# A change to a kernel

A Trainium2 kernel in raw Bass. Each change is traced through the code before it is run; then its result is given, and at the end why.

## The inputs

From the reference program:

~~~python
kernel_name = 'mk_xattn_seq_d2_seqx_r4_78b9ad'
~~~

The reference program's inputs, by name, type and shape:

~~~text
x: float32 [16, 128, 512]
ctx_2048: float32 [16, 128, 512]
L0_xattn_ln1_w: float32 [512]
L0_xattn_ln1_b: float32 [512]
L0_xattn_ln2_w: float32 [512]
L0_xattn_ln2_b: float32 [512]
L0_xattn_maa_x: float32 [512]
L0_xattn_maa_w1: float32 [512, 160]
L0_xattn_maa_w2: float32 [5, 32, 512]
L0_xattn_maa_stack: float32 [5, 512]
L0_xattn_time_decay: float32 [512]
L0_xattn_decay_w1: float32 [512, 64]
L0_xattn_decay_w2: float32 [64, 512]
L0_xattn_faaaa: float32 [32, 16]
L0_xattn_Wr: float32 [512, 512]
L0_xattn_Wk: float32 [512, 512]
L0_xattn_Wv: float32 [512, 512]
L0_xattn_Wg: float32 [512, 512]
L0_xattn_Wo: float32 [512, 512]
L0_xattn_gn_w: float32 [512]
L0_xattn_gn_b: float32 [512]
L0_xattn_ffn_maa_k: float32 [512]
L0_xattn_ffn_maa_r: float32 [512]
L0_xattn_ffn_Wk: float32 [512, 512]
L0_xattn_ffn_Wr: float32 [512, 512]
L0_xattn_ffn_Wv: float32 [512, 512]
L1_xattn_ln1_scale: float32 [512]
L1_xattn_ln1_offset: float32 [512]
L1_xattn_wq1: float32 [512, 2048]
L1_xattn_bq1: float32 [2048]
L1_xattn_wk1: float32 [512, 2048]
L1_xattn_bk1: float32 [2048]
L1_xattn_wv1: float32 [512, 2048]
L1_xattn_bv1: float32 [2048]
L1_xattn_wo1: float32 [2048, 512]
L1_xattn_bo1: float32 [512]
L1_xattn_bias_k1: float32 [1, 1, 16, 128]
L1_xattn_bias_v1: float32 [1, 1, 16, 128]
L1_xattn_ln2_scale: float32 [512]
L1_xattn_ln2_offset: float32 [512]
L1_xattn_wq2: float32 [512, 2048]
L1_xattn_bq2: float32 [2048]
L1_xattn_wk2: float32 [512, 2048]
L1_xattn_bk2: float32 [2048]
L1_xattn_wv2: float32 [512, 2048]
L1_xattn_bv2: float32 [2048]
L1_xattn_wo2: float32 [2048, 512]
L1_xattn_bo2: float32 [512]
L1_xattn_bias_k2: float32 [1, 1, 16, 128]
L1_xattn_bias_v2: float32 [1, 1, 16, 128]
L1_xattn_ln_mlp_scale: float32 [512]
L1_xattn_ln_mlp_offset: float32 [512]
L1_xattn_w_fc1: float32 [512, 2048]
L1_xattn_b_fc1: float32 [2048]
L1_xattn_w_fc2: float32 [2048, 512]
L1_xattn_b_fc2: float32 [512]
~~~

## The kernel

This version passes the check below. Parts that the changes do not touch are left out, as marked.

~~~python
import math
from contextlib import ExitStack
import numpy as np
import concourse.bass as bass
from concourse import mybir
ALU = mybir.AluOpType
ACT = mybir.ActivationFunctionType
AX = mybir.AxisListType.X
F32 = mybir.dt.float32
FR = mybir.dt.float32r
P = 128
B, L, E = 16, 128, 512
EC = E // P
NQ = B // 4
QT = 4 * L
HS = 16
EPS = 1e-5
NH, KD = 16, 128
F = 2048
SCALE = float(KD) ** -0.5
LORA = 32
# ... lines 22 to 24 left out
VEC = {n: i * EC for i, n in enumerate(VEC_NAMES)}
NV = len(VEC_NAMES) * EC
class Steps:
    def __init__(self, engine, sem, base=0):
        self.engine, self.sem, self.base, self.n = engine, sem, base, 0
    def link(self, instruction):
        self.n += 1
        instruction.then_inc(self.sem, 1)
        self.engine.wait_ge(self.sem, self.base + self.n)
# ... lines 34 to 37 left out
def layernorm_stats(v, x4, stats, mv, rstd, bn_done, stats_ready, n, steps=4):
# ... lines 39 to 43 left out
        ins = v.bn_aggr(mv[:, b, :], stats[:, b, :])
    ins.then_inc(stats_ready, 1)
def layernorm_dve(v, x4, xn4, stats, mv, std, rstd, bn_done, stats_ready, std_ready, xn0_ready, n, link):
    layernorm_stats(v, x4, stats, mv, rstd, bn_done, stats_ready, n)
    v.wait_ge(std_ready, n + 1)
    link(v.reciprocal(rstd[:, :], std[:, :]))
    for b in range(4):
        v.tensor_scalar(xn4[:, b, :], x4[:, b, :], mv[:, b, 0:1], rstd[:, b:b + 1], ALU.subtract,
                        ALU.mult).then_inc(xn0_ready, 1)
def time_mix(nc, io, x2, common):
    MIX = [None, 1, 2, 0, 3, 4]
    STEPS = 32
    with ExitStack() as ctx:
        def sb(n, s, d=F32):
            return ctx.enter_context(nc.sbuf_tensor("tm_" + n, s, d))
# ... lines 59 to 63 left out
        def ps(n, s):
            return ctx.enter_context(nc.psum_tensor("tm_" + n, s, F32))
        def sem(n):
            return ctx.enter_context(nc.semaphore("tm_" + n))
        vec, ident, eps, xq, xres, raw = [common[n] for n in ("vec", "ident", "eps", "xq", "xres", "raw")]
# ... lines 69 to 85 left out
        stats = sb("stats", [P, 4, 6])
        mv = sb("mv", [P, 4, 2])
        std = sb("std", [P, 4])
        rstd = sb("rstd", [P, 4])
# ... lines 90 to 112 left out
        first_in, const_in = sem("first_in"), sem("const_in")
        wv_in, wkr_in, spread_in, late_in = sem("wv_in"), sem("wkr_in"), sem("spread_in"), sem("late_in")
        w_hi_ready, w_ready = sem("w_hi_ready"), sem("w_ready")
        x_in = [sem("x_in%d" % b) for b in range(2)]
        s0_in, res_in, res_added = sem("s0_in"), sem("res_in"), sem("res_added")
        x2_out, cm_first_in = common["x2_out"], common["cm_first_in"]
        ready, pad_ready = sem("ready"), sem("pad_ready")
        ln_step, stats_ready, std_ready, xn0_ready = sem("ln_step"), sem("stats_ready"), sem("std_ready"), sem("xn0_ready")
        xnT_full, xn_ready, sx_ready = sem("xnT_full"), sem("xn_ready"), sem("sx_ready")
# ... lines 122 to 149 left out
        FIRST = (("vec", vec), ("ident", ident), ("prev1", prev), ("lora1", lora1), ("dec1", dec1))
        N_FIRST = 16 * len(FIRST)
# ... lines 152 to 156 left out
        def _(sp):
            def load_x(q, b):
                sp.dma_start(xq[:, b, :], io["x"][bass.ds(q * 4 + b, 1)].rearrange("a t e -> (a t) e")).then_inc(x_in[b // 3], 16)
            for b in range(4):
                load_x(0, b)
            for name, tile in FIRST:
                sp.dma_start(tile[:], io[name]).then_inc(first_in, 16)
            sp.dma_start(wv[:], io["l0w"][0]).then_inc(wv_in, 16)
            sp.dma_start(raw_lora2, io["lora2r"][:, 0:4, :]).then_inc(spread_in, 16)
            sp.dma_start(raw_lora2_last, io["lora2r"][:, 4:5, :]).then_inc(spread_in, 16)
            for name, tile in CONSTS:
                sp.dma_start(tile[:], io[name]).then_inc(const_in, 16)
            def store(q):
                sp.wait_ge(res_added, q * 4 + 4)
                sp.dma_start(x2[bass.ds(q * 4, 4)].rearrange("b t e -> t b e"), xres[:]).then_inc(x2_out, 16)
            def load_rows(q):
                sp.wait_ge(xn0_ready, q * 4)
# ... lines 174 to 185 left out
            for q in range(NQ):
                sp.wait_ge(x2_out, q * 16 + 16)
                sp.dma_start(xres[:], io["x"][bass.ds(q * 4, 4)].rearrange("b t e -> t b e")).then_inc(res_in, 16)
                if q < NQ - 2:
                    load_rows(q + 2)
                if q < NQ - 1:
# ... lines 192 to 198 stand in the diff
                sp.dma_start((wv, wk, wr)[w], io["l0w"][5 + w]).then_inc(cm_first_in, 16)
            store(NQ - 1)
        @block.gpsimd
        def _(gp):
            gp.memset(eps[:], EPS).then_inc(ready, 1)
# ... lines 204 to 209 left out
            def receptance_key(q, f):
# ... lines 211 to 218 left out
                gp.tensor_tensor(quad3(h5[:]), quad3(rr[:, f, :]), kk[:, f, :, 1:L + 1], ALU.mult).then_inc(rk_ready, 1)
            def value_lo(q, c):
                gp.wait_ge(v_hi_ready, q * 3 + c)
                gp.tensor_tensor(quad3(v_lo[:, c % 2, :]), vv[:, c, :, 0:L], quad3(v_hi[:, c % 2, :]), ALU.subtract).then_inc(v_split_ready, 1)
            def bonus(q, f):
# ... lines 224 to 226 left out
                gp.tensor_tensor(quad3(bb[:, f % 2, :]), quad3(ew[:]), vv[:, f, :, 1:L + 1], ALU.mult).then_inc(bonus_used, 1)
            def gate_mix(q, c):
                gp.wait_ge(xg_mixed, q * 4 + (c + 1))
                gp.tensor_tensor(xg[:, c, :], xg[:, c, :], sx[:, c, :], ALU.mult).then_inc(xg_ready, 1)
                gp.wait_ge(xg_ready, q * 8 + (2 * c + 1))
                gp.tensor_tensor(quad3(xg[:, c, :]), quad3(xg[:, c, :]), xn[:, c, :, 1:L + 1], ALU.add).then_inc(xg_ready, 1)
            def add_bonus(q, f):
                gp.wait_ge(att_ready, q * 4 + (f + 1))
                gp.wait_ge(bonus_used, q * 8 + (f * 2 + 2 if f < 3 else 6))
                gp.tensor_tensor(h5[:], h5[:], bb[:, f % 2, :], ALU.add).then_inc(bonus_used, 1)
            gp.wait_ge(w_ready, 1)
            gp.memset(wd[:], 0.0).then_inc(ready, 1)
# ... lines 239 to 274 left out
        def _(act):
            def roots(q):
                act.wait_ge(stats_ready, q + 1)
                act.activation(std[:, :], mv[:, :, 1], ACT.Sqrt, bias=eps[:]).then_inc(std_ready, 1)
            def norm_apply(q, b):
                if b == 0:
                    act.wait_ge(ln_step, q * 6 + 6)
                act.activation(xa[:, b, :], xq[:, b, :], ACT.Identity, bias=shiftb[:, b:b + 1],
                               scale=rstd[:, b:b + 1]).then_inc(xn0_ready, 1)
            def normalised(q, c):
                act.wait_ge(xnT_full, q * 4 + (c + 1))
                act.activation(xn[:, c, :, 1:L + 1], quad3(xnT[c]), ACT.Identity,
                               bias=vec[:, VEC["ln1_b"] + c:VEC["ln1_b"] + c + 1],
# ... lines 288 to 319 left out
            def body(q, first, last=False):
# ... lines 321 to 372 left out
                if first:
                    act.wait_ge(const_in, N_CONST)
# ... lines 375 to 377 left out
                for t in range(STEPS):
# ... lines 379 to 383 left out
                    for f in range(EC):
# ... lines 385 to 401 left out
                        if not last and t == (20, 22, 24, 28)[f]:
                            norm_apply(q + 1, f)
                    if not last and t == 15:
                        roots(q + 1)
            def joint(q):
# ... lines 407 to 410 left out
                attended(q, 3)
                square(q, 3)
                deviation(q, 3)
# ... lines 414 to 419 stand in the diff
            roots(0)
            for b in range(4):
                norm_apply(0, b)
            act.wait_ge(first_in, N_FIRST)
# ... lines 424 to 428 left out
            with act.Fori(1, NQ - 1) as q:
                body(q, False)
                joint(q)
            body(NQ - 1, False, True)
            closing(NQ - 1)
        @block.vector
        def _(v):
            def norm_stats(q, b):
                if b == 0:
                    v.wait_ge(x_in[0], q * 48 + 48)
                elif b == 3:
                    v.wait_ge(x_in[1], q * 16 + 16)
                v.bn_stats(stats[:, b, :], xq[:, b, :]).then_inc(ln_step, 1)
            def norm_gather(q):
                v.wait_ge(ln_step, q * 6 + 4)
                v.memset(rstd[:, :], 1.0)
                for b in range(4):
                    ins = v.bn_aggr(mv[:, b, :], stats[:, b, :])
                ins.then_inc(stats_ready, 1)
            def norm_scale(q):
                v.wait_ge(std_ready, q + 1)
                v.reciprocal(rstd[:, :], std[:, :]).then_inc(ln_step, 1)
            def norm_shift(q):
                v.wait_ge(ln_step, q * 6 + 5)
                v.scalar_tensor_tensor(out=shiftb[:, :], in0=mv[:, :, 0], scalar=-1.0, in1=rstd[:, :],
                                       op0=ALU.mult, op1=ALU.mult).then_inc(ln_step, 1)
            def shift(q):
# ... lines 456 to 459 left out
                for c in range(EC):
                    v.wait_ge(xn_ready, q * 4 + (c + 1))
                    v.tensor_tensor(quad3(sx[:, c, :]), xn[:, c, :, 0:L], xn[:, c, :, 1:L + 1], ALU.subtract).then_inc(sx_ready, 1)
# ... lines 463 to 489 left out
            def gated(q, f):
# ... lines 491 to 493 left out
                b_ = VEC["gn_b"] + f
# ... lines 495 to 503 left out
            def body(q, first, last=False):
# ... lines 505 to 513 left out
                for t in range(STEPS):
# ... lines 515 to 520 left out
                    v.tensor_tensor(pair4, pair4, kk[:, g:g + 1, :, 0:L].broadcast_to([P, 2, 4, L]), ALU.mult).then_inc(scanned, 1)
# ... lines 522 to 524 left out
                    for d in range(2):
                        v.tensor_tensor_scan(state[t % 2][:, d, :], wd[:, g].rearrange("p b t -> p (b t)"), pair[:, d, :], 0.0,
                                             ALU.mult, ALU.add).then_inc(scanned, 1)
# ... lines 528 to 536 left out
            def joint(q):
                more = q + 2 < NQ
                if more:
                    norm_stats(q + 2, 0)
                    norm_stats(q + 2, 1)
# ... lines 542 to 545 left out
                if more:
                    norm_stats(q + 2, 2)
                    norm_stats(q + 2, 3)
                    norm_gather(q + 2)
# ... lines 550 to 554 left out
                    mix(q + 1, 1, c)
                mixes(q + 1, 2)
                for c in range(EC):
# ... lines 558 to 565 stand in the diff
            v.memset(std[:], 1.0)
            for b in range(4):
                norm_stats(0, b)
            norm_gather(0)
            norm_scale(0)
            norm_shift(0)
            v.wait_ge(first_in, N_FIRST)
            shift(0)
            v.wait_ge(const_in, N_CONST)
            for f in range(EC):
                u = VEC["faaaa"] + f
                v.tensor_scalar(head_sum_u[:, f, :], head_sum[:], vec[:, u:u + 1], None, ALU.mult)
# ... lines 578 to 580 left out
            v.tensor_tensor(lora2p[32:64, 0:4, :], raw_lora2[32:64], lora2p[32:64, 0:4, :], ALU.subtract)
            v.tensor_tensor(lora2p[32:64, 4:5, :], raw_lora2_last[32:64], lora2p[32:64, 4:5, :], ALU.subtract).then_inc(w_ready, 1)
# ... lines 583 to 587 left out
            for q in range(1, NQ - 1):
# ... lines 589 to 593 left out
        def _(pe):
# ... lines 595 to 603 left out
            def transposes(q, c):
                pe.wait_ge(xn0_ready, q * 4 + 4)
# ... lines 606 to 608 left out
            def lora(q, k, c):
                pe.wait_ge(xf_ready, q * 20 + (c + 1))
                rows = (P, LORA)[k]
# ... lines 612 to 885 left out
            pe.wait_ge(first_in, N_FIRST)
# ... lines 887 to 894 left out
def channel_mix(nc, io, x2, x3, common, early):
    with ExitStack() as ctx:
        def sb(n, s, d=F32):
            return ctx.enter_context(nc.sbuf_tensor("cm_" + n, s, d))
        def ps(n, s):
            return ctx.enter_context(nc.psum_tensor("cm_" + n, s, F32))
        def sem(n):
            return ctx.enter_context(nc.semaphore("cm_" + n))
        vec, ident, eps, prev, xq, xres = [common[n] for n in ("vec", "ident", "eps", "prev0", "xq", "xres")]
        gate, relu, gy = [common["raw"][:, j * EC:(j + 1) * EC, :] for j in range(3)]
# ... lines 905 to 907 left out
        stats = sb("stats", [P, 4, 6])
        mv = sb("mv", [P, 4, 2])
        std = sb("std", [P, 4])
        rstd = sb("rstd", [P, 4])
        lnx = sb("lnx", [P, 4, E])
# ... lines 913 to 916 left out
        x_lo = [sb("xk_lo", [P, EC, QT], FR), sb("xr_lo", [P, EC, QT], FR)]
        k2_hi = sb("k2_hi", [P, EC, QT], FR)
        k2_lo = sb("k2_lo", [P, EC, QT], FR)
# ... lines 920 to 926 stand in the diff
        ln_step, xnT_full, xn_ready, prev_ready = sem("ln_step"), sem("xnT_full"), sem("xn_ready"), sem("prev_ready")
        sx_ready, xf_ready, hi_ready, split_ready = sem("sx_ready"), sem("xf_ready"), sem("hi_ready"), sem("split_ready")
        k_full, r_full, y_full, relu_ready = sem("k_full"), sem("r_full"), sem("y_full"), sem("relu_ready")
# ... lines 930 to 933 left out
        @block.sync
        def _(sp):
# ... lines 936 to 946 stand in the diff
                    sp.dma_start(early["sv"][:], io["wv"][0]).then_inc(early["wv_in"], 16)
                    sp.dma_start(early["hv"][:], io["head_vec"]).then_inc(early["const_in"], 16)
# ... lines 949 to 955 stand in the diff
        def _(gp):
            gp.memset(rest[:], 0.0).then_inc(x3_out, 16)
        @block.scalar
        def _(act):
            def split_w(j):
                act.wait_ge(first_in, N_FIRST)
                act.activation(w_hi[:, j], raw[j][:], ACT.Copy).then_inc(w_hi_ready, 1)
            def roots(q):
                act.wait_ge(stats_ready, q + 1)
                act.activation(std[:, :], mv[:, :, 1], ACT.Sqrt, bias=eps[:]).then_inc(std_ready, 1)
            def normalised(q):
                act.wait_ge(xnT_full, q + 1)
                for c in range(EC):
                    act.activation(xn[:, c, :, 1:L + 1], tr[:, c, :].rearrange("p (b t) -> p b t", b=4), ACT.Identity,
                                   bias=vec[:, VEC["ln2_b"] + c:VEC["ln2_b"] + c + 1],
                                   scale=vec[:, VEC["ln2_w"] + c:VEC["ln2_w"] + c + 1]).then_inc(xn_ready, 1)
# ... lines 972 to 982 left out
            def gates(q):
                for b in range(4):
# ... lines 985 to 991 stand in the diff
            mix_hi(0, 1)
# ... lines 993 to 999 stand in the diff
                mix_hi(q + 1, 0)
# ... lines 1001 to 1006 stand in the diff
                v.wait_ge(w_hi_ready, j + 1)
                v.tensor_tensor(w_lo[:, j], raw[j][:], w_hi[:, j], ALU.subtract).then_inc(w_ready, 1)
            def link(q):
                def step(ins):
# ... lines 1011 to 1022 stand in the diff
                for c in range(EC):
                    v.wait_ge(xn_ready, q * 4 + (c + 1))
                    v.tensor_tensor(sx[:, c, :].rearrange("p (b t) -> p b t", b=4), xn[:, c, :, 0:L],
                                    xn[:, c, :, 1:L + 1], ALU.subtract).then_inc(sx_ready, 1)
            def mix(q, j, name):
                for c in range(EC):
                    v.wait_ge(sx_ready, q * 4 + (c + 1))
                    m = VEC[name] + c
                    v.scalar_tensor_tensor(out=xf[j][:, c, :].rearrange("p (b t) -> p b t", b=4),
                                           in0=sx[:, c, :].rearrange("p (b t) -> p b t", b=4), scalar=vec[:, m:m + 1],
                                           in1=xn[:, c, :, 1:L + 1], op0=ALU.mult, op1=ALU.add).then_inc(xf_ready, 1)
                for c in range(EC):
                    v.wait_ge(hi_ready, q * 8 + (4 * j + c + 1))
                    v.tensor_tensor(x_lo[j][:, c, :], xf[j][:, c, :], x_hi[j][:, c, :], ALU.subtract).then_inc(split_ready, 1)
            def first_mix():
                v.tensor_copy(xn[:, :, :, 0], prev[:, :, 0:4]).then_inc(prev_ready, 1)
                v.wait_ge(prev_ready, 1)
                for c in range(EC + 1):
                    if c < EC:
                        v.wait_ge(xn_ready, c + 1)
                        v.tensor_tensor(sx[:, c, :].rearrange("p (b t) -> p b t", b=4), xn[:, c, :, 0:L],
                                        xn[:, c, :, 1:L + 1], ALU.subtract).then_inc(sx_ready, 1)
                        v.wait_ge(sx_ready, c + 1)
                        m = VEC["ffn_maa_k"] + c
                        v.scalar_tensor_tensor(out=xf[0][:, c, :].rearrange("p (b t) -> p b t", b=4),
                                               in0=sx[:, c, :].rearrange("p (b t) -> p b t", b=4), scalar=vec[:, m:m + 1],
                                               in1=xn[:, c, :, 1:L + 1], op0=ALU.mult, op1=ALU.add).then_inc(xf_ready, 1)
                    if c > 0:
                        v.wait_ge(hi_ready, c)
                        v.tensor_tensor(x_lo[0][:, c - 1, :], xf[0][:, c - 1, :], x_hi[0][:, c - 1, :], ALU.subtract).then_inc(split_ready, 1)
            def square(q):
                for c in range(EC):
                    v.wait_ge(relu_ready, q * 4 + (c + 1))
                    v.tensor_tensor(xf[0][:, c, :], relu[:, c, :], relu[:, c, :], ALU.mult).then_inc(k2_ready, 1)
                for c in range(EC):
                    v.wait_ge(k2_hi_ready, q * 4 + (c + 1))
                    v.tensor_tensor(k2_lo[:, c, :], xf[0][:, c, :], k2_hi[:, c, :], ALU.subtract).then_inc(k2_split_ready, 1)
            def add(q):
                v.wait_ge(res_in, q * 16 + 16)
                for b in range(4):
                    v.wait_ge(gate_ready, q * 4 + (b + 1))
                    v.wait_ge(y_full, q * 4 + (b + 1))
                    v.tensor_tensor(gy[:, b, :], gate[:, b, :], mm[:, b, :], ALU.mult).then_inc(gated, 1)
# ... lines 1066 to 1072 stand in the diff
            mix(0, 1, "ffn_maa_r")
# ... lines 1074 to 1080 stand in the diff
                mix(q + 1, 0, "ffn_maa_k")
# ... lines 1082 to 1095 stand in the diff
                    if read is not None:
                        pe.wait_ge(gated, read + (f + 1))
                    for c in range(EC):
# ... lines 1099 to 1102 left out
            def receptances(q):
                for b in range(4):
                    for c in range(EC):
                        pe.wait_ge(split_ready, q * 8 + (4 + c + 1))
                        ins = mm3(pe, tr[:, b, :], (x_hi[1][:, c, b * P:(b + 1) * P], x_lo[1][:, c, b * P:(b + 1) * P]),
                                  (w_hi[:, 1, c, :], w_lo[:, 1, c, :]), c == 0, c == EC - 1)
                    ins.then_inc(r_full, 1)
            def values(q):
                for b in range(4):
                    for c in range(EC):
                        pe.wait_ge(k2_split_ready, q * 4 + (c + 1 if b == 0 else 4))
# ... lines 1114 to 1120 stand in the diff
                pe.wait_ge(split_ready, c + 1)
                for f in range(EC):
                    ins = mm3(pe, mm[:, f, :], (w_hi[:, 0, c, f * P:(f + 1) * P], w_lo[:, 0, c, f * P:(f + 1) * P]),
                              (x_hi[0][:, c, :], x_lo[0][:, c, :]), c == 0, c == EC - 1)
                    if c == EC - 1:
                        ins.then_inc(k_full, 1)
            with pe.Fori(0, NQ - 1) as q:
# ... lines 1128 to 1134 stand in the diff
            receptances(NQ - 1)
            values(NQ - 1)
def cross_attend(nc, io, x3, out, common, early):
    HT = 8
    G = NH // 2
    KW = L + 1
    BANK_Q, BANK_K, BANK_O, BANK_SC = 0, 1, 2, 5
    CTX_BANKS = (7, 4)
# ... lines 1143 to 1149 stand in the diff
        def sb(n, s, d=F32):
            return ctx.enter_context(nc.sbuf_tensor("ca_" + n, s, d))
        def two(n, s):
            return (sb(n + "_hi", s, FR), sb(n + "_lo", s, FR))
        def sem(n):
            return ctx.enter_context(nc.semaphore("ca_" + n))
# ... lines 1156 to 1161 left out
        vec, ident, eps = common["vec"], common["ident"], common["eps"]
        at = common["at"]
        hv, sk, sv, bvr = early["hv"], early["sk"], early["sv"], early["bvr"]
# ... lines 1165 to 1167 left out
        xres = [common["raw"][:, 0:HT, :], early["ctx"]]
        lt = common["raw"][:, HT:HT + 4, :]
        stats = sb("stats", [P, 4, 6])
        mv = sb("mv", [P, 4, 2])
        std = sb("std", [P, 4])
        rstd = sb("rstd", [P, 4])
# ... lines 1174 to 1189 left out
        qT = [common["xres"][:, i, :] for i in range(2)]
        kT = [sb("k%d" % i, [P, 4, KW]) for i in range(2)]
        vT = [common["xq"][:, 2 * i:2 * i + 2, :].rearrange("p a (b m) -> p (a b) m", b=2) for i in range(2)]
        pr = sb("pr", [P, 4, KW])
        pT = [common["xres"][:, 2 + i, :] for i in range(2)]
# ... lines 1195 to 1197 left out
        uT = [[alias("u%d_%s" % (i, part), [P, QT], at[n] + (4096, 6144)[k], FR) for k, part in enumerate(("hi", "lo"))]
              for i, n in enumerate(("xq", "xres"))]
# ... lines 1200 to 1204 left out
        ps = ctx.enter_context(nc.psum_tensor("ca_ps", [P, 8, QT], F32))
        const_in, dv_in, wk_in, wv_in, c_in = [early[n] for n in ("const_in", "dv_in", "wk_in", "wv_in", "c_in")]
        x3_out = common["x3_out"]
        bo_in, dv_ready = sem("bo_in"), sem("dv_ready")
        x_in = [sem("x_in%d" % quad) for quad in range(2)]
        out_done = [sem("out_done%d" % quad) for quad in range(2)]
        c_hi, c_split = sem("c_hi"), sem("c_split")
# ... lines 1212 to 1218 stand in the diff
        q_full, k_full, v_full, o_full = sem("q_full"), sem("k_full"), sem("v_full"), sem("o_full")
        q_out, k_out, v_out, o_out, kcol = sem("q_out"), sem("k_out"), sem("v_out"), sem("o_out"), sem("kcol")
        sc_full, softmax_step, exp_done = sem("sc_full"), sem("softmax_step"), sem("exp_done")
# ... lines 1222 to 1228 left out
        class Unit:
            def __init__(self, h, st, g, quad):
                self.h, self.st, self.g, self.quad = h, st, g, quad
                self.n = g * 2 + ((h * 2 + st) * 16 + quad)
                self.wq = g + (h * 24 + st * 8)
                self.wkv = g + (h * 16 + st * 8)
                self.o = g * 2 + (h * 48 + st * 16 + quad)
                self.ln = (h * 3 + st) * 2 + quad
                self.stage = h * 2 + st
# ... lines 1238 to 1291 left out
        def _(sp):
# ... lines 1293 to 1326 left out
            for h in range(2):
                for i in range(16):
# ... lines 1329 to 1334 left out
                    if more:
# ... lines 1336 to 1338 left out
                        sp.dma_start(bvr[:], io["bvb"][(kv + 1) % 16]).then_inc(dv_in, 16)
# ... lines 1340 to 1343 left out
                    sp.dma_start(sk[:], io["wk"][(kv + 1) % 16]).then_inc(wk_in, 16)
# ... lines 1345 to 1373 left out
        def _(gp):
            def value_bias(i):
                gp.wait_ge(dv_in, 16 * (i + 1))
                if i > 0:
                    gp.wait_ge(v_out, i * 4)
                gp.tensor_tensor(dv[:], bvr[:, 0, :], bvr[:, 1, :], ALU.subtract).then_inc(dv_ready, 1)
# ... lines 1380 to 1385 stand in the diff
            def weight_sums(C):
                i, n = C.wq, C.ws * 10
                a11, a12 = sq[:, 0:2, 0:P], sq[:, 2:4, 0:P]
                a21, a22 = sq[:, 0:2, P:2 * P], sq[:, 2:4, P:2 * P]
                gp.wait_ge(wq_in, 16 * (i + 1))
                gp.tensor_tensor(ws_raw[:, 0], a21, a22, ALU.add).then_inc(ws_step, 1)
                gp.tensor_tensor(ws[0][:, 0], a21, a22, ALU.add).then_inc(ws_step, 1)
                gp.wait_ge(ws_step, n + 1)
                gp.tensor_tensor(ws_raw[:, 1], ws_raw[:, 0], a11, ALU.subtract).then_inc(ws_step, 1)
                gp.tensor_tensor(ws[0][:, 1], ws_raw[:, 0], a11, ALU.subtract).then_inc(ws_step, 1)
                gp.wait_ge(ws_step, n + 3)
                gp.tensor_tensor(ws_raw[:, 2], a12, ws_raw[:, 1], ALU.subtract).then_inc(ws_step, 1)
                gp.tensor_tensor(ws[0][:, 2], a12, ws_raw[:, 1], ALU.subtract).then_inc(ws_step, 1)
                gp.wait_ge(ws_step, n + 6)
                gp.tensor_tensor(ws[1][:], ws_raw[:], ws[0][:], ALU.subtract).then_inc(ws_step, 1)
            def weight_sum_in_place(C):
                a11, a21 = sq[:, 0:2, 0:P], sq[:, 0:2, P:2 * P]
                hi, lo, raw = [t[:, 0:2, P:2 * P] for t in (wq[0], wq[1], wq_raw)]
                gp.tensor_tensor(raw, a11, a21, ALU.subtract).then_inc(ws_step, 1)
                gp.tensor_tensor(hi, a11, a21, ALU.subtract).then_inc(ws_step, 1)
                gp.wait_ge(ws_step, C.ws * 10 + 9)
                gp.tensor_tensor(lo, raw, hi, ALU.subtract).then_inc(ws_step, 1)
# ... lines 1408 to 1434 left out
        def _(act):
# ... lines 1436 to 1441 left out
            def p1_out(C, out, bank):
                act.wait_ge(fast_full, C.fast * 7 + 1)
                act.activation(out, ps[:, bank, 0:HALF], ACT.Copy).then_inc(p1_read, 1)
# ... lines 1445 to 1447 left out
            def query_out(C, hd, bank):
                act.wait_ge(q_full, C.plain + (hd + 1))
                wait_apart(act)
                act.activation(qT[hd][:], ps[:, bank, :], ACT.Identity, bias=head_col(C, "bq", hd)).then_inc(q_out, 1)
            def rows_hi(C):
# ... lines 1453 to 1455 left out
                act.wait_ge(t_raw, C.rows * 4 + 2)
                act.activation(t12[C.h][0][:, C.quad], t12_raw[C.h][:, C.quad], ACT.Copy).then_inc(t_hi, 1)
                act.wait_ge(t_raw, C.rows * 4 + 3)
                act.activation(t4[0][:, C.quad], t4_raw[:, C.quad], ACT.Copy).then_inc(t_hi, 1)
                act.wait_ge(t_raw, C.rows * 4 + 4)
                act.activation(h2[0][:, 0:2, at:at + HALF], third(C), ACT.Copy).then_inc(t_hi, 1)
            def key_out(C, hd):
                act.wait_ge(k_full, C.n * 2 + (hd + 1))
                wait_apart(act)
                act.activation(kT[hd][:, :, 0:L].rearrange("p b (j s) -> p b s j", s=TB), ps[:, BANK_K, :].rearrange("p (b s j) -> p b s j", b=4, j=4), ACT.Identity,
                               bias=head_col(C, "bk", hd)).then_inc(k_out, 1)
            def exps(A, hd):
                act.wait_ge(softmax_step, A.n * 10 + (5 * hd + 2))
                for b in range(4):
                    o = (b % 2) * KW
                    ins = act.activation(pr[:, b, :], ps[:, BANK_SC + b // 2, o:o + KW], ACT.Exp,
                                         bias=nbs[hd][:, b:b + 1], scale=SCALE, accum_out=sms[hd][:, b:b + 1])
                ins.then_inc(exp_done, 1)
            def context_hi(A, hd):
                act.wait_ge(pv_full, A.n * 2 + (hd + 1))
# ... lines 1476 to 1488 stand in the diff
                        act.wait_ge(lh_dve, ln * 2 + (c + 1))
                    else:
                        act.wait_ge(lh_act, ln * 2 + (c - 1))
                    act.activation(h2[0][:, c, quad * QT:(quad + 1) * QT], lt[:, c, :], ACT.Copy).then_inc(h_hi, 1)
# ... lines 1493 to 1496 left out
            def first():
                C = Unit(0, 0, 0, 0)
                split_one(wk, sk, wk_in, wk_hi, 0)
                act.wait_ge(c_in[0], 16)
# ... lines 1501 to 1514 stand in the diff
                exps(A, 0)
                key_out(C, 0)
# ... lines 1517 to 1519 left out
                roots(C.ln)
                split_one(wk, sk, wk_in, wk_hi, C.wkv + 1)
                context_hi(A, 0)
                context_hi(A, 1)
                norm_hi(C.ln, C.st, 1)
# ... lines 1525 to 1528 left out
            def plain_slot(A, C):
                exps(A, 0)
                query_out(C, 0, BANK_Q)
                if C.quad == 0:
                    split_one(wv, sv, wv_in, wv_hi, C.wkv)
# ... lines 1534 to 1597 left out
            def gelus(M, k):
# ... lines 1599 to 1602 left out
                act.activation(gelu[:, k, :], ps[:, M.banks[k], :], ACT.Gelu,
                               bias=hv[:, bass.ds(M.g * 2 + (10 * NH + k), 1)]).then_inc(gelu_step, 1)
# ... lines 1605 to 1636 left out
        def _(v):
# ... lines 1638 to 1691 left out
            def rows_lo(C):
# ... lines 1693 to 1695 left out
                v.wait_ge(t_hi, C.rows * 3 + 2)
                v.tensor_tensor(t4[1][:, C.quad], t4_raw[:, C.quad], t4[0][:, C.quad], ALU.subtract).then_inc(t_split, 1)
                v.wait_ge(t_hi, C.rows * 3 + 3)
                v.tensor_tensor(h2[1][:, 0:2, at:at + HALF], third(C), h2[0][:, 0:2, at:at + HALF], ALU.subtract).then_inc(t_split, 1)
            def split_one(w, raw, w_hi, w_split, i):
                v.wait_ge(w_hi, i + 1)
                v.tensor_tensor(w[1][:], raw[:], w[0][:], ALU.subtract).then_inc(w_split, 1)
            def value_out(C, i):
                v.wait_ge(v_full, C.n * 2 + (i + 1))
                v.wait_ge(dv_ready, C.wkv + 1)
                v.tensor_tensor(vT[C.quad][:, 2 * i:2 * i + 2, :], ps[:, BANK_O + i, :].rearrange("p (b m) -> p b m", b=2),
                                dv[:].rearrange("p (a m) -> p a m", a=1).broadcast_to([P, 2, 256]), ALU.subtract).then_inc(v_out, 1)
            def key_col(C, hd):
                v.wait_ge(k_full, C.n * 2 + (hd + 1))
                col = (C.st * 5 + HV["bias_k"]) * NH + hd
                v.tensor_scalar(kT[hd][:, :, L:KW], hv[:, bass.ds(C.g * 2 + col, 1)].rearrange("p (a b) -> p a b", b=1).broadcast_to([P, 4, 1]),
                                1.0, None, ALU.mult).then_inc(kcol, 1)
            def row_max(A, hd):
                v.wait_ge(sc_full, A.n * 2 + (hd + 1))
                sc = ps[:, BANK_SC:BANK_SC + 2, 0:2 * KW].rearrange("p a (b k) -> p a b k", b=2)
                v.tensor_reduce(mxs[hd][:].rearrange("p (a b) -> p a b", a=2), sc, AX, ALU.max).then_inc(softmax_step, 1)
                v.wait_ge(softmax_step, A.n * 10 + (5 * hd + 1))
                v.tensor_scalar(nbs[hd][:], mxs[hd][:], -SCALE, None, ALU.mult).then_inc(softmax_step, 1)
            def normalise(A, hd):
# ... lines 1720 to 1722 left out
                v.tensor_tensor(pr[:, :, 0:L], pr[:, :, 0:L],
                                rss[hd][:].rearrange("p (a b) -> p a b", b=1).broadcast_to([P, 4, L]), ALU.mult).then_inc(softmax_step, 1)
# ... lines 1725 to 1727 left out
            def context_lo(A, hd):
                v.wait_ge(ct_hi, A.n * 2 + (hd + 1))
                v.scalar_tensor_tensor(out=cT[hd][1][:], in0=ps[:, CTX_BANKS[hd], :], scalar=head_col(A, "bias_v", hd),
                                       in1=cT[hd][0][:], op0=ALU.add, op1=ALU.subtract).then_inc(ct_split, 1)
            def add_output(U, b):
                v.wait_ge(bo_added, U.ln + 1)
                v.wait_ge(o_full, U.o * 4 + (b + 1))
                v.tensor_tensor(xres[U.h][:, U.quad * 4 + b, :], xres[U.h][:, U.quad * 4 + b, :], ps[:, BANK_O + b % 2, :],
                                ALU.add).then_inc(o_out, 1)
            def batch_stats(h, quad, batches):
# ... lines 1738 to 1744 stand in the diff
                ins.then_inc(stats_ready, 1)
            def norm_stats(ln, h, quad):
# ... lines 1747 to 1755 stand in the diff
                for b in range(4):
                    v.tensor_scalar(lt[:, b, :], xres[h][:, quad * 4 + b, :], mv[:, b, 0:1], rstd[:, b:b + 1], ALU.subtract,
                                    ALU.mult).then_inc(xn0_ready, 1)
            def norm_lo(ln, st, quad, U, added=0):
# ... lines 1760 to 1766 stand in the diff
                    v.wait_ge(h_hi, ln * 4 + (c + 1))
                    v.tensor_tensor(h2[1][:, c, quad * QT:(quad + 1) * QT], lt[:, c, :], h2[0][:, c, quad * QT:(quad + 1) * QT],
                                    ALU.subtract).then_inc(h_split, 1)
            def ctx_lo(n):
                v.wait_ge(c_hi, n + 4)
                quad = n % 2
                v.tensor_tensor(c2[1][:, :, quad * QT:(quad + 1) * QT], xres[1][:, quad * 4:quad * 4 + 4, :],
                                c2[0][:, :, quad * QT:(quad + 1) * QT], ALU.subtract).then_inc(c_split, 1)
            def first():
                C = Unit(0, 0, 0, 0)
                split_one(wk, sk, wk_hi, wk_split, 0)
                for c in range(EC):
# ... lines 1779 to 1796 stand in the diff
            def second(A, C):
                row_max(A, 0)
                if C.h == 1 and C.st == 0:
                    v.wait_ge(x_in[1], 32)
                if C.st == 1:
# ... lines 1802 to 1809 left out
                norm_apply(C.ln, C.h, 1)
# ... lines 1811 to 1815 left out
                norm_lo(C.ln, C.st, 1, A)
# ... lines 1817 to 1985 left out
        def _(pe):
# ... lines 1987 to 2061 left out
            def outputs(U, lhs, w, values=None, batches=range(4)):
                pe.wait_ge(wo_split, w + 1)
                for b in batches:
                    if values is not None and b < 2:
                        pe.wait_ge(v_out, values + (b - 1))
                    if b > 0 or not (isinstance(U.g, int) and U.o == 0):
                        pe.wait_ge(o_out, U.o * 4 + (b - 1))
                    for k in range(2):
                        if values is not None and b == 0:
                            pe.wait_ge(ct_split, U.n * 2 + (k + 1))
                        ins = mm3(pe, ps[:, BANK_O + b % 2, :], [t[:, b * L:(b + 1) * L] for t in lhs[k]],
# ... lines 2073 to 2076 left out
            def norm_transpose(ln, queries, keys):
                pe.wait_ge(q_out, queries)
                pe.wait_ge(k_out, keys)
                for b in range(4):
                    pe.wait_ge(xn0_ready, ln * 4 + (b + 1))
                    for c in range(EC):
                        ins = pe.transpose(ps[:, LN_BANKS[c], b * P:(b + 1) * P], lt[:, b, c * P:(c + 1) * P], ident[:])
# ... lines 2084 to 2089 stand in the diff
                key(C, 1)
# ... lines 2091 to 2097 stand in the diff
            def passing(A, C):
                scores(A, 0)
                pe.wait_ge(q_out, C.n * 2)
# ... lines 2101 to 2108 left out
                norm_transpose(C.ln, C.n * 2, C.n * 2 + 2)
# ... lines 2110 to 2112 left out
            def second(A, C):
                if C.h == 1 and C.st == 0:
# ... lines 2115 to 2203 left out
            whole(pe, first, second, plain_slot, slot, turn, mlp_turn, mlp_second, mlp_slot, mlp_last)
def build(nc, io, out):
    x2 = nc.dram_tensor("x2_dram", (B, L, E), F32, kind="Internal").ap()
    x3 = nc.dram_tensor("x3_dram", (B, L, E), F32, kind="Internal").ap()
    with ExitStack() as whole:
        def sb(n, s, d=F32):
            return whole.enter_context(nc.sbuf_tensor(n, s, d))
        def sem(n):
            return whole.enter_context(nc.semaphore(n))
# ... lines 2213 to 2216 left out
        common = {"vec": sb("vec", [P, NV]), "ident": sb("ident", [P, P]), "eps": sb("eps", [P, 1]),
                  "prev0": sb("prev0", [P, EC, B]), "xq": placed("xq", [P, 4, E]), "xres": placed("xres", [P, 4, E]),
                  "raw": placed("raw", [P, 3 * EC, E]), "at": at, "cm_first_in": sem("cm_first_in"),
                  "x2_out": sem("x2_out"), "x3_out": sem("x3_out")}
        time_mix(nc, io, x2, common)
# ... lines 2222 to 2228 stand in the diff
    return np.ascontiguousarray(a.reshape(-1, EC, P).transpose(2, 0, 1).reshape(P, -1))
def w_tiles(w, m):
    k, n = w.shape
    return np.ascontiguousarray(w.reshape(k // P, P, n // m, m).transpose(2, 1, 0, 3))
def layouts(i):
# ... lines 2234 to 2242 left out
    a["vec"] = vec_table(np.stack(vecs))
    a["ident"] = np.eye(P, dtype=np.float32)
# ... lines 2245 to 2294 left out
~~~

## The check

Each version is built for the chip and then run in the instruction-level simulator with its race detector on. The run must end, and the outputs must be finite and agree with the reference within bounds. A version can fail by a data race, a semaphore race, a deadlock, NaN or inf, wrong values, a read of memory that it has not written, or a refusal by the build. The simulator fills memory that was never written with NaN and refuses most reads of bytes that still belong to an earlier tile. The race detector takes semaphore waits and drains, with what follows from them, as order. Queue order serves between TensorE's matmuls and transposes, except in the row-tile case below; on another engine it does not order a compute instruction's write after an earlier compute instruction's read, whatever the distance. It also counts as data races, when nothing orders them, two engines on one PSUM bank and 32-partition quadrant, reads included; two matmuls from different row tiles of one tiling mode into one bank and quadrant; and two Pool instructions in which different Q7 cores both read or both write the same 16 partitions, the cores being counted from each operand's start partition. A wait on an engine's compute instruction covers its earlier compute instructions. Most reads of SBUF or PSUM bytes last written under another tensor's name are refused, padding included.

## Change 1, to the kernel above

~~~diff
--- before.py
+++ after.py
@@ -192,7 +192,7 @@
                     load_states(q + 1)
                     store(q)
             sp.wait_ge(xn0_ready, NQ * 4)
-            sp.dma_start(xq[:], x2[0:4].rearrange("b t e -> t b e")).then_inc(cm_first_in, 16)
+            sp.dma_start(xq[:], x2[0:4].rearrange("b t e -> t b e")).then_inc(x_in[0], 16)
             sp.dma_start(common["prev0"][:], io["prev0"]).then_inc(cm_first_in, 16)
             for w, (full, count) in enumerate(((v_full, NQ * 4), (k_full, NQ * 4), (r_full, NQ * 4))):
                 sp.wait_ge(full, count)
@@ -414,6 +414,7 @@
                 front(q + 1, False)
             def closing(q):
                 attended(q, 3)
+                roots(NQ)
                 square(q, 3)
                 deviation(q, 3)
             act.wait_ge(ready, 1)
@@ -558,8 +559,19 @@
                     if c == 3:
                         residual(q)
                     mix(q + 1, 3, c)
+            def next_rows():
+                v.wait_ge(x_in[0], NQ * 48 + 16)
+                for b in range(4):
+                    v.bn_stats(stats[:, b, :], xq[:, b, :]).then_inc(ln_step, 1)
+                norm_gather(NQ)
+                norm_scale(NQ)
+                v.wait_ge(ln_step, NQ * 6 + 5)
+                for b in range(4):
+                    v.tensor_scalar(xq[:, b, :], xq[:, b, :], mv[:, b, 0:1], rstd[:, b:b + 1], ALU.subtract,
+                                    ALU.mult).then_inc(cm_first_in, 1)
             def closing(q):
                 gated(q, 2)
+                next_rows()
                 inverse(q, 3)
                 gated(q, 3)
                 residual(q)
@@ -920,7 +932,7 @@
         tr = ps("tr", [P, 4, QT])
         mm = ps("mm", [P, 4, QT])
         first_in, x2_out, x3_out = common["cm_first_in"], common["x2_out"], common["x3_out"]
-        N_FIRST = 16 * 5
+        N_FIRST = 16 * 4 + 4
         w_hi_ready, w_ready = sem("w_hi_ready"), sem("w_ready")
         x_in, res_in, added = sem("x_in"), sem("res_in"), sem("added")
         bn_done, stats_ready, std_ready, xn0_ready = sem("bn_done"), sem("stats_ready"), sem("std_ready"), sem("xn0_ready")
@@ -936,11 +948,16 @@
             sp.wait_ge(x2_out, NQ * 16 + 16)
             def load_and_store(q, more):
                 if more:
-                    sp.wait_ge(xn0_ready, q * 4 + 4)
+                    if isinstance(q, int):
+                        sp.wait_ge(xnT_full, 1)
+                    else:
+                        sp.wait_ge(xn0_ready, q * 4)
                     sp.dma_start(xq[:], x2[bass.ds(q * 4 + 4, 4)].rearrange("b t e -> t b e")).then_inc(x_in, 16)
                 sp.wait_ge(x3_out, q * 16 + 16)
                 sp.dma_start(xres[:], x2[bass.ds(q * 4, 4)].rearrange("b t e -> t b e")).then_inc(res_in, 16)
                 if not more:
+                    sp.wait_ge(xn0_ready, q * 4)
+                    sp.dma_start(xq[:], x3[0:4].rearrange("b t e -> t b e")).then_inc(x_in, 16)
                     sp.dma_start(early["ctx"][:, 0:4, :], io["ctxT"][:, :, 0:QT]).then_inc(early["c_in"][0], 16)
                     sp.dma_start(early["ctx"][:, 4:8, :], io["ctxT"][:, :, QT:2 * QT]).then_inc(early["c_in"][1], 16)
                     sp.dma_start(early["sk"][:], io["wk"][0]).then_inc(early["wk_in"], 16)
@@ -949,7 +966,8 @@
                     sp.dma_start(early["bvr"][:], io["bvb"][0]).then_inc(early["dv_in"], 16)
                 sp.wait_ge(added, q * 4 + 4)
                 sp.dma_start(x3[bass.ds(q * 4, 4)].rearrange("b t e -> t b e"), xres[:]).then_inc(x3_out, 16)
-            with sp.Fori(0, NQ - 1) as q:
+            load_and_store(0, True)
+            with sp.Fori(1, NQ - 1) as q:
                 load_and_store(q, True)
             load_and_store(NQ - 1, False)
         @block.gpsimd
@@ -985,7 +1003,6 @@
                     act.wait_ge(r_full, q * 4 + (b + 1))
                     act.activation(gate[:, b, :], tr[:, b, :], ACT.Sigmoid).then_inc(gate_ready, 1)
             split_w(0)
-            roots(0)
             normalised(0)
             mix_hi(0, 0)
             split_w(1)
@@ -993,7 +1010,7 @@
             split_w(2)
             act.wait_ge(w_ready, 3)
             with act.Fori(0, NQ - 1) as q:
-                roots(q + 1)
+                roots(q)
                 square(q)
                 gates(q)
                 normalised(q + 1)
@@ -1001,6 +1018,7 @@
                 mix_hi(q + 1, 1)
             square(NQ - 1)
             gates(NQ - 1)
+            roots(NQ - 1)
         @block.vector
         def _(v):
             def split_w(j):
@@ -1011,12 +1029,12 @@
                     ins.then_inc(ln_step, 1)
                     v.wait_ge(ln_step, q + 1)
                 return step
-            def norm(q, first=False):
-                if first:
-                    v.wait_ge(first_in, N_FIRST)
-                else:
-                    v.wait_ge(x_in, q * 16)
+            def norm(q):
+                v.wait_ge(x_in, q * 16 + 16)
                 layernorm_dve(v, xq, lnx, stats, mv, std, rstd, bn_done, stats_ready, std_ready, xn0_ready, q, link(q))
+            def next_rows():
+                v.wait_ge(x_in, NQ * 16)
+                layernorm_dve(v, xq, xq, stats, mv, std, rstd, bn_done, stats_ready, std_ready, early["xn0_ready"], NQ - 1, link(NQ - 1))
             def shift(q):
                 v.tensor_copy(xn[:, :, :, 0], prev[:, :, bass.ds(q * 4, 4)]).then_inc(prev_ready, 1)
                 v.wait_ge(prev_ready, q + 1)
@@ -1066,7 +1084,7 @@
                     v.wait_ge(gated, q * 4 + (b + 1))
                     v.tensor_tensor(xres[:, b, :], xres[:, b, :], gy[:, b, :], ALU.add).then_inc(added, 1)
             v.memset(std[:], 1.0)
-            norm(0, True)
+            v.wait_ge(first_in, N_FIRST)
             split_w(0)
             first_mix()
             split_w(1)
@@ -1074,7 +1092,7 @@
             split_w(2)
             with v.Fori(0, NQ - 1) as q:
                 v.wait_ge(xnT_full, q + 1)
-                norm(q + 1)
+                norm(q)
                 square(q)
                 shift(q + 1)
                 v.wait_ge(k2_split_ready, q * 4 + 4)
@@ -1082,14 +1100,15 @@
                 add(q)
                 mix(q + 1, 1, "ffn_maa_r")
             square(NQ - 1)
+            next_rows()
             add(NQ - 1)
         @block.tensor
         def _(pe):
-            def transpose(q):
-                for b in range(4):
-                    pe.wait_ge(xn0_ready, q * 4 + (b + 1))
+            def transpose(rows, ready, counts):
+                for b in range(4):
+                    pe.wait_ge(ready, counts[b])
                     for c in range(EC):
-                        ins = pe.transpose(tr[:, c, b * P:(b + 1) * P], lnx[:, b, c * P:(c + 1) * P], ident[:])
+                        ins = pe.transpose(tr[:, c, b * P:(b + 1) * P], rows[:, b, c * P:(c + 1) * P], ident[:])
                 ins.then_inc(xnT_full, 1)
             def keys(q, read=None):
                 for f in range(EC):
@@ -1114,7 +1133,7 @@
                         ins = mm3(pe, mm[:, b, :], (k2_hi[:, c, b * P:(b + 1) * P], k2_lo[:, c, b * P:(b + 1) * P]),
                                   (w_hi[:, 2, c, :], w_lo[:, 2, c, :]), c == 0, c == EC - 1)
                     ins.then_inc(y_full, 1)
-            transpose(0)
+            transpose(xq, first_in, [N_FIRST] * 4)
             pe.wait_ge(xn_ready, 4)
             pe.wait_ge(w_ready, 1)
             for c in range(EC):
@@ -1128,7 +1147,7 @@
                 pe.wait_ge(w_ready, 2)
                 receptances(q)
                 pe.wait_ge(gate_ready, q * 4 + 4)
-                transpose(q + 1)
+                transpose(lnx, xn0_ready, [q * 4 + b + 1 for b in range(4)])
                 pe.wait_ge(w_ready, 3)
                 values(q)
                 keys(q + 1, q * 4)
@@ -1143,7 +1162,7 @@
     TB = 32
     HALF = QT // 2
     Q_BANKS = (0, 2, 3, 4, 7)
-    LN_BANKS = (0, 1, 5, 6)
+    LN_BANKS, FIRST_BANKS = (0, 1, 5, 6), (0, 4, 5, 6)
     FC_BANKS = ((4, 7), (5, 6))
     HV = {"bq": 0, "bk": 1, "bias_k": 3, "bias_v": 4}
     with ExitStack() as ctx:
@@ -1212,7 +1231,7 @@
         wq_in, wo_in = sem("wq_in"), sem("wo_in")
         wq_hi, wk_hi, wv_hi, wo_hi = sem("wq_hi"), sem("wk_hi"), sem("wv_hi"), sem("wo_hi")
         wq_split, wk_split, wv_split, wo_split = sem("wq_split"), sem("wk_split"), sem("wv_split"), sem("wo_split")
-        norm_step, stats_ready, std_ready, xn0_ready = sem("norm_step"), sem("stats_ready"), sem("std_ready"), sem("xn0_ready")
+        norm_step, stats_ready, std_ready, xn0_ready = sem("norm_step"), sem("stats_ready"), sem("std_ready"), early["xn0_ready"]
         lnT_full, lh_dve, lh_act, h_hi, h_split = (sem("lnT_full"), sem("lh_dve"), sem("lh_act"),
                                                               sem("h_hi"), sem("h_split"))
         bo_added = sem("bo_added")
@@ -1380,6 +1399,8 @@
             def add_bo(h, st, quad):
                 gp.wait_ge(bo_in, 16 * (h * 3 + st + 1))
                 gp.wait_ge(xn0_ready, ((h * 3 + st) * 2 + quad) * 4 + 4)
+                if h == 0 and st == 0 and quad == 0:
+                    gp.wait_ge(x_in[0], 16)
                 for b in range(quad * 4, quad * 4 + 4):
                     ins = gp.tensor_tensor(xres[h][:, b, :], xres[h][:, b, :], bo[:], ALU.add)
                 ins.then_inc(bo_added, 1)
@@ -1476,13 +1497,13 @@
                 wait_apart(act)
                 act.activation(cT[hd][0][:], ps[:, CTX_BANKS[hd], :], ACT.Identity, bias=head_col(A, "bias_v", hd)).then_inc(ct_hi, 1)
             def roots(ln):
-                act.wait_ge(stats_ready, ln + 1)
+                act.wait_ge(stats_ready, ln)
                 act.activation(std[:, :], mv[:, :, 1], ACT.Sqrt, bias=eps[:]).then_inc(std_ready, 1)
             def norm_hi(ln, st, quad):
                 act.wait_ge(lnT_full, ln + 1)
                 for c in (2, 3):
                     w, b_ = VEC["s%d" % (st + 1)] + c, VEC["o%d" % (st + 1)] + c
-                    act.activation(lt[:, c, :], ps[:, LN_BANKS[c], :], ACT.Identity, bias=vec[:, b_:b_ + 1],
+                    act.activation(lt[:, c, :], ps[:, (LN_BANKS if ln else FIRST_BANKS)[c], :], ACT.Identity, bias=vec[:, b_:b_ + 1],
                                    scale=vec[:, w:w + 1]).then_inc(lh_act, 1)
                 for c in range(EC):
                     if c < 2:
@@ -1501,14 +1522,13 @@
                 for c in range(EC):
                     act.activation(c2[0][:, c, 0:QT], xres[1][:, c, :], ACT.Copy).then_inc(c_hi, 1)
                 split_one(wv, sv, wv_in, wv_hi, 0)
+                norm_hi(0, 0, 0)
                 act.wait_ge(const_in, 16)
                 key_out(C, 0)
-                roots(0)
                 key_out(C, 1)
                 split_q(0, 0)
                 split_q(0, 1)
                 ctx_hi(1)
-                norm_hi(0, 0, 0)
                 query_out(C, 0, BANK_Q)
                 query_out(C, 1, BANK_K)
             def second(A, C):
@@ -1738,7 +1758,7 @@
                 for b in batches:
                     v.bn_stats(stats[:, b, :], xres[h][:, quad * 4 + b, :]).then_inc(norm_step, 1)
             def joined_stats(ln):
-                v.wait_ge(norm_step, ln * 5 + 4)
+                v.wait_ge(norm_step, ln * 5 - 1)
                 v.memset(rstd[:, :], 1.0)
                 for b in range(4):
                     ins = v.bn_aggr(mv[:, b, :], stats[:, b, :])
@@ -1747,9 +1767,9 @@
                 batch_stats(h, quad, range(4))
                 joined_stats(ln)
             def norm_apply(ln, h, quad):
-                v.wait_ge(std_ready, ln + 1)
+                v.wait_ge(std_ready, ln)
                 v.reciprocal(rstd[:, :], std[:, :]).then_inc(norm_step, 1)
-                v.wait_ge(norm_step, ln * 5 + 5)
+                v.wait_ge(norm_step, ln * 5)
                 if ln > 0:
                     v.wait_ge(h_split, ln * 4)
                     v.wait_ge(t_raw, rows_summed(ln))
@@ -1760,7 +1780,7 @@
                 v.wait_ge(lnT_full, ln + 1)
                 for c in (0, 1):
                     w, b_ = VEC["s%d" % (st + 1)] + c, VEC["o%d" % (st + 1)] + c
-                    v.tensor_scalar(lt[:, c, :], ps[:, LN_BANKS[c], :], vec[:, w:w + 1], vec[:, b_:b_ + 1], ALU.mult, ALU.add).then_inc(lh_dve, 1)
+                    v.tensor_scalar(lt[:, c, :], ps[:, (LN_BANKS if ln else FIRST_BANKS)[c], :], vec[:, w:w + 1], vec[:, b_:b_ + 1], ALU.mult, ALU.add).then_inc(lh_dve, 1)
                 for c in range(EC):
                     if U is not None and c >= added:
                         add_output(U, c)
@@ -1779,18 +1799,15 @@
                     v.wait_ge(c_hi, c + 1)
                     v.tensor_tensor(c2[1][:, c, 0:QT], xres[1][:, c, :], c2[0][:, c, 0:QT], ALU.subtract).then_inc(c_split, 1)
                 split_one(wv, sv, wv_hi, wv_split, 0)
-                v.wait_ge(x_in[0], 16)
-                norm_stats(0, 0, 0)
+                norm_lo(0, 0, 0, None)
                 v.wait_ge(const_in, 16)
                 key_col(C, 0)
-                norm_apply(0, 0, 0)
                 key_col(C, 1)
                 split_q(0, 0)
                 split_q(0, 1)
                 ctx_lo(1)
                 value_out(C, 0)
                 value_out(C, 1)
-                norm_lo(0, 0, 0, None)
                 row_raws(C)
                 third_raw(C)
                 v.wait_ge(x_in[1], 16)
@@ -2084,6 +2101,11 @@
                 ins.then_inc(lnT_full, 1)
             def first():
                 C = Unit(0, 0, 0, 0)
+                pe.wait_ge(xn0_ready, 4)
+                for b in range(4):
+                    for c in range(EC):
+                        ins = pe.transpose(ps[:, FIRST_BANKS[c], b * P:(b + 1) * P], common["xq"][:, b, c * P:(c + 1) * P], ident[:])
+                ins.then_inc(lnT_full, 1)
                 for c in range(EC):
                     pe.wait_ge(c_split, c + 1)
                     key(C, 0, (c,))
@@ -2091,7 +2113,6 @@
                 value(C, 0, 0)
                 value(C, 1, 0)
                 pe.wait_ge(const_in, 16)
-                norm_transpose(0, 0, 2)
                 query(C, 0, BANK_Q)
                 query(C, 1, BANK_K)
                 pe.wait_ge(c_split, 5)
@@ -2222,7 +2243,8 @@
         early = {"hv": sb("ca_hv", [P, 11 * NH]), "ctx": placed("ca_xres1", [P, 8, E]), "sk": sb("ca_sk", [P, EC, 256]),
                  "sv": sb("ca_sv", [P, EC, 256]), "bvr": sb("ca_bvr", [P, 2, 256]),
                  "c_in": [sem("c_in%d" % quad) for quad in range(2)],
-                 "wk_in": sem("wk_in"), "wv_in": sem("wv_in"), "dv_in": sem("dv_in"), "const_in": sem("const_in")}
+                 "wk_in": sem("wk_in"), "wv_in": sem("wv_in"), "dv_in": sem("dv_in"), "const_in": sem("const_in"),
+                 "xn0_ready": sem("ca_xn0_ready")}
         channel_mix(nc, io, x2, x3, common, early)
         cross_attend(nc, io, x3, out, common, early)
 def vec_table(a):
~~~

### Trace

1. Hunks in order.
- time_mix SP: the `xq` reload now increments `x_in[0]` by 16 instead of `cm_first_in`.
- time_mix ScalarE: `roots(NQ)` added in `closing`.
- time_mix VectorE: `next_rows` normalises `xq` in place, with 4 increments of `cm_first_in`.
- channel_mix: `N_FIRST` becomes 68.
- channel_mix SP: trip 0 is peeled, the `xq` waits change, and `x3[0:4]` is loaded into `xq`.
- channel_mix ScalarE and VectorE: `roots`/`norm` shift down by one, and `next_rows` uses `early["xn0_ready"]`.
- channel_mix PE: `transpose` takes its rows, semaphore and counts.
- cross_attend: `FIRST_BANKS`, the shared `xn0_ready`, and an `x_in[0]` wait in `add_bo`. Counts of `stats_ready`, `std_ready` and `norm_step` drop by one norm. The first norm moves up, and `norm_transpose(0, 0, 2)` is removed.
- build: one new semaphore.

2. time_mix counts. `load_x` uses `x_in[b // 3]`, so `x_in[0]` gains 48 per quad: 192 after four, 208 after the reload. `NQ * 48 + 16` is 208. Could the reload's 16 meet an earlier wait? SP issues it after `xn0_ready >= 16`, so every norm_apply, and the stats before it, is over.

`ln_step` gains six per quad, 24 in total. Four bn_stats make 28 = `NQ * 6 + 4`; the reciprocal makes 29 = `NQ * 6 + 5`. `stats_ready` and `std_ready` each reach 5, which is what `roots(4)` and `norm_scale(4)` wait for.

3. Hazards in `next_rows`. ScalarE's norm_apply(3, ·) read `rstd` and `xq`; `xn0_ready` 16, the SP wait, the DMA and `x_in[0]` order the new writes behind them. On VectorE, `mv` and `rstd` were read by scalar_tensor_tensor of quad 3; the wait for 28 covers it. The old bn_aggr's read of `stats` is covered by `norm_scale(3)`, which waited for `std_ready`. The in-place tensor_scalar follows the wait for 29, so bn_stats has finished reading and `rstd` has landed. `mv` comes through `stats_ready` and `std_ready`. Input and output coincide exactly, so the two-port split moves no byte over an unread one.

4. Can `closing` deadlock? VectorE runs gated(q, 2), next_rows, inverse(q, 3). ScalarE runs attended(q, 3), roots(4), square, deviation. SP's reload waits for x2_out 64, which needs store(2), and for `xn0_ready` 16, which is reached in body(2). Neither needs quad 3's residual. The inside of `attended` is left out; its printed place gives it no need of inverse(q, 3).

5. `N_FIRST`: prev0 plus three weights is 64, plus four compute increments, 68. All waits on it ask for the full total, so no partial mixture can pass one.

6. channel_mix SP. Trip 0: `xnT_full >= 1` means PE has read `xq`, then x2[4:8] loads, x_in 16. VectorE norm(0) waits for 16 and gives xn0_ready 4. Trip 1 waits for 4, x_in 32. Trip 2 waits for 8, x_in 48. Tail: wait for 12, load x3[0:4], x_in 64; `next_rows` waits for `NQ * 16` = 64. Is x3[0:4] stored by then? `x3_out >= 64` is the memset's 16 plus three stores. It is.

7. channel_mix norms. PE transposes `lnx` at counts q*4+1 to q*4+4, matching norm(q). Does norm(1) overwrite `lnx` too soon? VectorE waits for `xnT_full >= 2`, the transpose of trip 0. ScalarE's roots(q) wants stats_ready q+1, and norm(q) gives it.

At the tail, VectorE is in next_rows waiting for std_ready 4 while ScalarE runs square(3), gates(3), roots(3). gates(3) needs PE receptances(3), whose inputs precede the loop exit. values(3) needs `k2_split_ready`, given by VectorE's square(3), which is earlier. SP issues the x3 load before its wait for `added` 16. No cycle. `link(3)` wants ln_step 4: norms 0, 1, 2 and this one. bn_done, whose lines are left out, takes n = 3 as its fourth use.

8. cross_attend counts. early xn0_ready is 4, as ln 0 would leave it. For ln = 1: norm_step 4 = `5 - 1`, then 5; stats_ready 1, std_ready 1. `ln` is built from h, st and quad, which are Python numbers, so `if ln` is a plain choice.

9. PE's `first` reads `common["xq"]`, last written under that name. vT[0] is in `xq` also: does `value_out(C, 0)` overwrite it early? VectorE's norm_lo(0) waits for `lnT_full >= 1` ahead of value_out, so the transposes are done.

10. PSUM banks. Transposes fill 0, 4, 5, 6; VectorE reads 0 and 4, ScalarE 5 and 6, while PE fills key bank 1 and value banks 2 and 3. All disjoint. Next come query writes to banks 0 and 1. Bank 0: query's operand is h2, whose completion `h_split` follows VectorE's PSUM read. Query's body is left out, but it must wait for that operand now as before.

11. The removed norm_transpose carried `k_out >= 2`. Does query(C, 1, BANK_K) overwrite bank 1 while key_out(C, 1) reads it? ScalarE runs key_out(C, 1), then split_q; VectorE's split follows that, and query needs the split weight. A wait on ScalarE's split covers its earlier key_out, so that order survives.

12. Removed `v.wait_ge(x_in[0], 16)`: who still touches xres[0] quad 0? `add_bo(0, 0, 0)` has the new wait, and add_output follows `bo_added`. row_raws reads lt after norm_lo's `h_hi` waits, which cover both engines' writes.

13. Deadlock in `first`? ScalarE's norm_hi needs lnT_full and lh_dve; VectorE's norm_lo comes after split_one(wv), whose ScalarE half precedes norm_hi. PE's transposes stand first. key(C, 1) may wait for key_out(C, 0), which follows norm_hi. This drains.

14. lt lies over channel_mix's gy, read by add(3). lt is written in another Block; gp's unguarded memset of `rest` and `v.memset(std[:], 1.0)` at a Block's start into newly allocated memory already depend on Blocks being separated. Whether h2 shares bytes with anything live earlier is in left-out lines.

15. Weighing: no printed count or order breaks. The riskiest new access is the query write into bank 1, closed by the split_q order; next is the in-place `xq` write, closed by `v.wait_ge(ln_step, NQ * 6 + 5)`. A pass is expected, with the left-out query lines and h2 placement as residual risk.

Verdict before the run: it passes the check (chance of passing: 80 in 100).

### Result

The version passed the check.

## Why change 1 passed

A near version failed with a semaphore race:

~~~text
SemaphoreRace: PE (I-5269) waits for semaphore $100 cm_first_in >= 65, which can be met part-way through SP (I-115) (incremented it to 16), SP (I-117) (incremented it to 32), SP (I-119) (incremented it to 48), SP (I-121) (incremented it to 64): on hardware the wait may pass before all of it has landed.
~~~

From that version to this one:

~~~diff
--- before.py
+++ after.py
@@ -1105,7 +1105,7 @@
         @block.tensor
         def _(pe):
-            def transpose(rows, ready, done):
-                for b in range(4):
-                    pe.wait_ge(ready, done + (b + 1))
+            def transpose(rows, ready, counts):
+                for b in range(4):
+                    pe.wait_ge(ready, counts[b])
                     for c in range(EC):
                         ins = pe.transpose(tr[:, c, b * P:(b + 1) * P], rows[:, b, c * P:(c + 1) * P], ident[:])
@@ -1134,5 +1134,5 @@
                                   (w_hi[:, 2, c, :], w_lo[:, 2, c, :]), c == 0, c == EC - 1)
                     ins.then_inc(y_full, 1)
-            transpose(xq, first_in, N_FIRST - 4)
+            transpose(xq, first_in, [N_FIRST] * 4)
             pe.wait_ge(xn_ready, 4)
             pe.wait_ge(w_ready, 1)
@@ -1148,5 +1148,5 @@
                 receptances(q)
                 pe.wait_ge(gate_ready, q * 4 + 4)
-                transpose(lnx, xn0_ready, q * 4)
+                transpose(lnx, xn0_ready, [q * 4 + b + 1 for b in range(4)])
                 pe.wait_ge(w_ready, 3)
                 values(q)
~~~

The delicate place is channel_mix's first transposes, which read `xq` behind `cm_first_in`. That semaphore now mixes two kinds of increment: four DMAs (`prev0` and three weights) give 64, and `next_rows` gives 4 more, one per row block, so `N_FIRST` is `16 * 4 + 4` = 68.

A wait for 68 can be met only when everything has landed. The passing line is `transpose(xq, first_in, [N_FIRST] * 4)`.

The near version called `transpose(xq, first_in, N_FIRST - 4)`, and `pe.wait_ge(ready, done + (b + 1))` then asked for 65, 66, 67 and 68. The message names PE's wait `>= 65` and the four SP DMAs. Four VectorE increments plus 61 of the DMAs' 64 make 65 while a DMA is unfinished. The Trainium skill's DMA page says an intermediate value does not tell which bytes have landed; the refusal itself comes from the message.

By arithmetic, 65 still needs at least one VectorE increment, and the k-th wait at least k. The rows themselves therefore seem covered, and harm on a chip is doubtful (not run).

The trace in hindsight. Step 5 decided it: 64 plus 4 is 68, and the printed waits on `first_in` ask for the full total, which is exactly what the near version broke at 65. Step 15 ranked other places as riskiest and did not return to this one. Steps 4, 10, 11, 12 and 14 lean on left-out lines (`attended`, query's body, `row_raws`, where `h2` lies). The pass settles these for the simulator only: the query writes into banks 0 and 1 and the in-place write of `xq` raised no race.

To carry over. When compute increments are added to a semaphore that DMAs also increment, check that every wait on it asks for the full total of both, or that each increment it does not count is ordered after the wait or after the increments it counts, because a partial count can otherwise be met while a DMA has not finished.
